# A change to a kernel

A Trainium2 kernel in Tile for eight cores. Each change is traced through the code before it is run; then its result is given, and at the end why.

## The inputs

From the reference program:

~~~python
kernel_name = 'mk_recurrent_d1_jaxref_r4_bee71b'
~~~

The reference program's inputs, by name, type and shape, before any split over the cores:

~~~text
L0_attn_x: bfloat16 [8, 512, 512]
L0_attn_W_in: bfloat16 [2048, 512]
L0_attn_conv_w: bfloat16 [1024, 1, 4]
L0_attn_conv_b: bfloat16 [1024]
L0_attn_W_x: bfloat16 [33, 1024]
L0_attn_A_log: bfloat16 [1024, 16]
L0_attn_dt_bias: bfloat16 [1024]
L0_attn_out_W: bfloat16 [512, 1024]
L0_attn_D: bfloat16 [1024]
L0_ffn_ln1_w: bfloat16 [512]
L0_ffn_ln2_w: bfloat16 [512]
L0_ffn_Wq: bfloat16 [512, 512]
L0_ffn_Wk: bfloat16 [512, 512]
L0_ffn_Wv: bfloat16 [512, 512]
L0_ffn_Wo: bfloat16 [512, 512]
L0_ffn_A: bfloat16 [512, 16]
L0_ffn_B: bfloat16 [16, 2048]
L0_ffn_W_in_base: bfloat16 [2048, 512]
L0_ffn_W_up_base: bfloat16 [2048, 512]
L0_ffn_W_down: bfloat16 [512, 2048]
~~~

## The kernel

This version passes the check below. Parts that the changes do not touch are left out, as marked.

~~~python
import contextlib
import concourse.bass as bass
import concourse.tile as tile
from concourse import mybir
F32 = mybir.dt.float32
BF = mybir.dt.bfloat16
OP = mybir.AluOpType
ACT = mybir.ActivationFunctionType
AX = mybir.AxisListType
GROUP = [list(range(8))]
def input_shard_spec():
    return {"L0_attn_x": (("core_a", "core_b", "hbm"), None, None)}
def kernel(tc, ins, outs):
    nc = tc.nc
    out = outs[0]
    x_in = ins["L0_attn_x"]
    PE, DVE, SC, GP, SP = nc.tensor, nc.vector, nc.scalar, nc.gpsimd, nc.sync
    TC = 64
    NCH = 512 // TC
    NSTEP = NCH * 4
    NEG = -1e30
    SAFE = 60.0
    with contextlib.ExitStack() as es:
        cp = es.enter_context(tc.sbuf_pool(name="cp", bufs=1))
        wp = es.enter_context(tc.sbuf_pool(name="wp", bufs=2))
        pmm = es.enter_context(tc.psum_pool(name="pmm", bufs=4))
        parg = es.enter_context(tc.psum_pool(name="parg", bufs=1))
        es.enter_context(tc.manual_schedule())
        pend = []
        live = [0]
        done = set()
        def pop1():
            n, fn, key, _ = pend.pop(0)
            fn()
            done.add(key)
            live[0] -= n
        def mm_tile(shape, dt=F32):
            while live[0] >= 4:
                if pend:
                    pop1()
                else:
                    late.pop(0)()
            live[0] += 1
            return pmm.tile(shape, dt, name="mm", tag="mm")
        def after(fn, key=None, n=1, act=False):
            pend.append((n, fn, key, act))
        def need(*keys):
            while any(k in keys for _, _, k, _ in pend):
                pop1()
        def flush():
            while pend:
                pop1()
        late = []
        HALF = "half"
        def after2(act_fn, dve_fn, key=None):
            def second():
                dve_fn()
                live[0] -= 1
                done.add(key)
            def first():
                if act_fn is not None:
                    act_fn()
                late.append(second)
            pend.append((0, first, None, True))
        def half_start():
            todo = late[:]
            late.clear()
            for fn in todo:
                fn()
            flush()
        def t1k(dt=BF, shape=(128, 512)):
            return wp.tile(list(shape), dt, name="t1k", tag="t1k", bufs=5)
        def t1p():
            return wp.tile([128, 512], BF, name="t1p", tag="t1p", bufs=3)
        x_sb = cp.tile([128, 4, 512], BF, name="x_sb")
        xv = x_in[0].rearrange("(tt p) d -> p tt d", p=128)
        SP.dma_start(out=x_sb[:, 0, :], in_=xv[:, 0, :])
        cw = cp.tile([128, 8, 4], BF, name="cw")
        SC.dma_start(out=cw[:], in_=ins["L0_attn_conv_w"][:, 0, :].rearrange("(j p) k -> p j k", p=128))
        winx = cp.tile([128, 4, 1024], BF, name="winx", tag="W0")
        winz = cp.tile([128, 4, 1024], BF, name="winz", tag="W1")
# ... lines 82 to 84 left out
        wx_n = cp.tile([33, 1024], BF, name="wx_n", tag="qk")
        SC.dma_start(out=wx_n[:], in_=ins["L0_attn_W_x"][:, :])
        al = wp.tile([128, 8, 16], BF, name="al", bufs=1)
        SC.dma_start(out=al[:], in_=ins["L0_attn_A_log"][:, :].rearrange("(j g) s -> g j s", g=128))
        cbm = cp.tile([128, 1024], BF, name="cbm", tag="w2")
        DVE.memset(cbm[:], 0.0)
        SC.dma_start(out=cbm[0:1, :], in_=ins["L0_attn_conv_b"][:].unsqueeze(0))
        dtb = wp.tile([128, 8], BF, name="dtb", bufs=1)
        SC.dma_start(out=dtb[:], in_=ins["L0_attn_dt_bias"][:].rearrange("(p j) -> p j", p=128))
        dcol = cp.tile([128, 8], BF, name="dcol")
        SP.dma_start(out=x_sb[:, 1:4, :], in_=xv[:, 1:4, :])
        SP.dma_start(out=dcol[:], in_=ins["L0_attn_D"][:].rearrange("(j p) -> p j", p=128))
        ln1 = cp.tile([128, 4], BF, name="ln1")
        ln2 = cp.tile([128, 4], BF, name="ln2")
        SP.dma_start(out=ln1[:], in_=ins["L0_ffn_ln1_w"][:].rearrange("(k p) -> p k", p=128))
        SP.dma_start(out=ln2[:], in_=ins["L0_ffn_ln2_w"][:].rearrange("(k p) -> p k", p=128))
        lnf = cp.tile([128, 2, 4], F32, name="lnf")
        setup = cp.tile([128, 3, 128], F32, name="setup")
        identf = setup[:, 0, :]
        ident = cp.tile([128, 128], BF, name="ident")
        GP.memset(identf, 1.0)
        GP.affine_select(out=identf, in_=identf, compare_op=OP.is_equal, fill=0.0, base=0,
                         pattern=[[-1, 128]], channel_multiplier=1)
        GP.tensor_copy(ident[:], identf)
        negm = cp.tile([128, 128], BF, name="negm")
# ... lines 110 to 112 left out
        negt = cp.tile([128, 128], BF, name="negt")
# ... lines 114 to 117 left out
        ones = cp.tile([128, 128], BF, name="ones")
# ... lines 119 to 121 left out
        xs = cp.tile([128, 8, 515], BF, name="xs", tag="B1")
        DVE.memset(xs[:, :, 0:3], 0.0)
        abuf = []
        for i in range(3):
            a = cp.tile([128, 32, TC], F32, name=f"abuf{i}")
            DVE.memset(a[:, :, 0:1], 0.0)
            abuf.append(a)
        mlo = cp.tile([128, 1], F32, name="mlo")
        DVE.tensor_reduce(mlo[:], setup[:, 0, 1::32], AX.X, OP.add)
        maskj = cp.tile([128, 8], F32, name="maskj")
        maskh = cp.tile([128, 8], BF, name="maskh")
        DVE.tensor_reduce(maskj[:], identf.rearrange("p (s j) -> p j s", j=8), AX.X, OP.add)
        DVE.tensor_scalar(maskh[:], maskj[:], 0.5, None, OP.mult)
        cmz = cp.tile([128, 66 * 32], BF, name="cmz")
        mv = cp.tile([128, 4, 2], F32, name="mv")
        rs = cp.tile([128, 2, 4], F32, name="rs")
        mhalf = cp.tile([128, 2, 4], F32, name="mhalf")
        DVE.memset(mhalf[:], -0.5)
        xnT = cp.tile([128, 4, 512], BF, name="xnT", tag="xnT")
        h1T = cp.tile([128, 4, 512], BF, name="h1T")
        bm = h1T[:].rearrange("p k t -> p (k t)")
        h2T = cp.tile([128, 4, 512], BF, name="h2T")
        def ln_stats(lo, hi):
            for tt in range(lo, hi):
                st = wp.tile([128, 6], F32, name="st")
                DVE.bn_stats(st[:], x_sb[:, tt, :])
                DVE.bn_aggr(mv[:, tt, :], st[:])
            DVE.tensor_scalar(rs[:, 0, lo:hi], mv[:, lo:hi, 1], 1e-5, None, OP.add)
            DVE.tensor_scalar(rs[:, 1, lo:hi], mv[:, lo:hi, 1], 1.0 + 1e-6, 1e-11, OP.mult, OP.add)
            GP.tensor_tensor(rs[:, :, lo:hi], rs[:, :, lo:hi], mhalf[:, :, lo:hi], OP.pow)
        def xn_tile(tt, w):
            xn = t1k()
            DVE.tensor_scalar(xn[:], x_sb[:, tt, :], mv[:, tt, 0:1], rs[:, w, tt:tt + 1], OP.subtract, OP.mult)
            return xn
        def xnT_tile(tt, xn):
            pt = mm_tile([128, 4, 128], BF)
            for k in range(4):
                PE.transpose(pt[:, k, :], xn[:, k * 128:(k + 1) * 128], ident[:])
            after(lambda: DVE.tensor_copy(xnT[:, :, tt * 128:(tt + 1) * 128], pt[:]), "xnT")
        cdiag = cp.tile([128, 8, 4, 128], BF, name="cdiag", tag="B2")
        cwf = cp.tile([128, 8, 4], F32, name="cwf")
        def cdiag_dve(j):
            for k in range(4):
                DVE.tensor_scalar(cdiag[:, j, k, :], ident[:], cwf[:, j, k:k + 1], None, OP.mult)
# ... lines 166 to 181 left out
        e3 = wp.tile([128, 3, 128], BF, name="e3", bufs=1)
# ... lines 183 to 185 left out
        atr = cp.tile([128, 4, 8, 128], BF, name="atr")
        ad = nc.dram_tensor("a_rows", [3, 128, 128], BF)
# ... lines 188 to 191 left out
        ddiag = cp.tile([128, 8, 128], BF, name="ddiag")
        dcf = cp.tile([128, 8], F32, name="dcf")
# ... lines 194 to 198 left out
        wxT = cp.tile([128, 8, 33], BF, name="wxT")
        wrep = cp.tile([128, 2, 8, 128], BF, name="wrep", tag="na")
# ... lines 201 to 216 left out
        dts = wp.tile([128, 1], F32, name="dts", bufs=1)
# ... lines 218 to 221 left out
        dtm = cp.tile([128, 1], F32, name="dtm")
        acol = cp.tile([128, 128], F32, name="acol")
        def dt_consts():
            pm = mm_tile([128, 129])
            PE.matmul(pm[:, 0:1], onesm, dts[:], start=True, stop=True)
            PE.transpose(pm[:, 1:129], efm, identf)
            DVE.tensor_copy(dtm[:], pm[:, 0:1])
            DVE.tensor_scalar(acol[:], pm[:, 1:129], -1.0, None, OP.mult)
            live[0] -= 1
        ln_stats(1, 4)
        xns = [xn_tile(tt, 0) for tt in range(1, 4)]
        scratch = [nc.dram_tensor(f"xsc{c}", [8, 128, TC], BF) for c in range(NCH)]
        sz = cp.tile([128, 8, 512], BF, name="sz")
        st_ = [dict() for _ in range(4)]
        def inproj():
            need("xnT")
            for j in range(8):
                p = mm_tile([128, 384])
                for k in range(4):
                    PE.matmul(p[:], winx[:, k, j * 128:(j + 1) * 128], xnT[:, k, 128:512],
                              start=(k == 0), stop=(k == 3))
                after(lambda j=j, p=p: SC.copy(xs[:, j, 131:515], p[:]), f"xs{j // 4}", act=True)
                yield 0.8
        def zproj(lo, hi):
            need("xnT")
            for j in range(lo, hi):
                p = mm_tile([128, 512])
                for k in range(4):
                    PE.matmul(p[:], winz[:, k, j * 128:(j + 1) * 128], xnT[:, k, :],
                              start=(k == 0), stop=(k == 3))
                th = t1k()
                after2(lambda p=p, th=th: SC.activation(th[:], p[:], ACT.Tanh, scale=0.5),
                       lambda j=j, p=p, th=th: DVE.scalar_tensor_tensor(sz[:, j, :], th[:], 1.0, p[:], OP.add, OP.mult),
                       ("sz", j))
                yield 1.0
        def conv(P):
            xc = cp.tile([128, 8, 128], BF, name=f"xc{P}")
            st_[P]["xc"] = xc
            for jh in range(2):
# ... lines 261 to 270 left out
                def store(ccs):
                    for cc in ccs:
                        SP.dma_start(out=scratch[P * 2 + cc][:, :, :].rearrange("j g t -> g j t"),
                                     in_=xc[:, :, cc * TC:(cc + 1) * TC])
                if P == 0:
                    def c(jh=jh, pf=pf, xo=xo, store=store):
                        SC.activation(xo, pf, ACT.Silu, scale=2.0)
                        if jh == 1:
                            store((0,))
                    after(c)
                else:
                    th = t1k()
                    def d(jh=jh, pf=pf, xo=xo, th=th, store=store):
                        DVE.scalar_tensor_tensor(xo, th[:], 1.0, pf, OP.add, OP.mult)
                        if jh == 1:
                            store((0, 1))
                    after2(lambda pf=pf, th=th: SC.activation(th[:], pf, ACT.Tanh), d, ("xc", P, jh))
                yield 2.0
        def pqs(Ps):
            for P in Ps:
# ... lines 291 to 298 left out
                cb = cp.tile([128, 128], BF, name=f"cb{P}")
                bdt = cp.tile([128, 128], BF, name=f"bdt{P}")
                st_[P].update(cb=cb, bdt=bdt)
                def c2(P, pb, vm):
                    dt = wp.tile([128, 128], F32, name="dt")
                    DVE.tensor_tensor(dt[:], pb[:, 0, :], vm[:], OP.max)
                    dh = wp.tile([128, 128], BF, name="dh")
                    DVE.tensor_copy(dh[:], dt[:])
                    rr = cp.tile([128, 128], BF, name=f"rr{P}")
                    DVE.scalar_tensor_tensor(rr[:], dh[:], mlo[:], dt[:], OP.mult, OP.subtract)
                    DVE.tensor_tensor(st_[P]["bdt"][:], pb[:, 1, :], dt[:], OP.mult)
                    a0 = cp.tile([128, 2, 128], BF, name=f"a0{P}")
                    for cc in range(2):
                        SC.activation(a0[:, cc, :], acol[:], ACT.Exp, scale=dt[:, cc * TC:cc * TC + 1])
                    st_[P].update(rr=rr, a0=a0)
                    st_[P][f"done{P}"] = True
                def c(P=P, pq=pq, cb=cb, c2=c2):
                    vm = wp.tile([128, 128], F32, name="vm")
                    pb = t1k(F32, (128, 2, 128))
                    DVE.tensor_scalar(vm[:], pq[:, 0, :], dtm[:], 30.0, OP.add, OP.min)
                    if P == 0:
                        DVE.tensor_scalar(pb[:, 0, :], pq[:, 0, :], dtm[:], None, OP.add)
                    else:
                        SC.activation(pb[:, 0, :], pq[:, 0, :], ACT.Identity, bias=dtm[:])
                    if P != 3:
                        SC.preload_act_table_set("natural_log_exp_and_others")
                    SC.activation(vm[:], vm[:], ACT.Exp)
                    SC.activation(vm[:], vm[:], ACT.Ln, bias=1.0)
                    SC.copy(pb[:, 1, :], pq[:, 1, :])
                    SC.copy(cb[:], pq[:, 2, :])
                    late.append(lambda: c2(P, pb, vm))
                after(c, f"pq{P}")
                yield 1.6
        us, pas, hs = {}, {}, {}
        def uload(n):
            if n >= NSTEP:
                return
            c, pc = divmod(n, 4)
            if f"done{c // 2}" not in st_[c // 2]:
                run_until(c // 2)
            u = wp.tile([128, 32, TC], BF, name="u", bufs=4)
            SP.dma_start(out=u[:].rearrange("p g t -> p (g t)"),
                         in_=scratch[c][:, pc * 32:(pc + 1) * 32, :].rearrange("j g t -> j (g t)")
                         .unsqueeze(0).to_broadcast([16, 8, 32 * TC]))
            us[n] = u
        def umul(n, e, bs=(0, 1)):
# ... lines 345 to 350 left out
            for b in bs:
                ub = u[:, b * 16:b * 16 + 16, :]
                e.tensor_tensor(ub, ub, st_[P]["bdt"][:, cc * TC:(cc + 1) * TC].unsqueeze(1)
                                .to_broadcast([128, 16, TC]), OP.mult)
            if c > 0 and 1 in bs:
                tmp = wp.tile([128, 32], F32, name="tmp")
                GP.tensor_tensor(tmp[:], st_[P]["a0"][:, cc, gs], hs[c - 1][:, gs, TC - 1], OP.mult)
                GP.tensor_tensor(u[:, :, 0], u[:, :, 0], tmp[:], OP.add)
        def args(n):
            if n >= NSTEP:
                return
            c, pc = divmod(n, 4)
            P, cc = divmod(c, 2)
            pas[n] = [parg.tile([128, 8, TC], F32, name=f"arg{r}") for r in range(4)]
            for q in range(8):
                for r in range(4):
                    PE.matmul(pas[n][r][:, q, :], atr[32 * r:32 * r + 3, pc, q, :],
                              st_[P]["rr"][32 * r:32 * r + 3, cc * TC:(cc + 1) * TC], start=True, stop=True)
        def exps(n, b):
            if n >= NSTEP:
                return
            a = abuf[n % 3]
            for r in (2 * b, 2 * b + 1):
                SC.activation(a[:, r * 8:r * 8 + 8, 1:TC], pas[n][r][:, :, 1:TC], ACT.Exp)
        def scan(n, b):
            c, pc = divmod(n, 4)
            if c not in hs:
                hs[c] = wp.tile([128, 128, TC], BF, name="h")
            lo = pc * 32 + b * 16
            DVE.tensor_tensor_scan(hs[c][:, lo:lo + 16, :].rearrange("p g t -> p (g t)"),
                                   abuf[n % 3][:, b * 16:b * 16 + 16, :].rearrange("p g t -> p (g t)"),
                                   us[n][:, b * 16:b * 16 + 16, :].rearrange("p g t -> p (g t)"),
                                   0.0, OP.mult, OP.add)
        def cmz_write(c):
            P, cc = divmod(c, 2)
            (DVE if c == NCH - 1 else GP).tensor_tensor(cmz[:, 32:32 + 64 * 32].rearrange("p (t x) -> p t x", x=32)[:, :, 0:8],
                              st_[P]["cb"][:, cc * TC:(cc + 1) * TC].unsqueeze(2).to_broadcast([128, TC, 8]),
                              maskh[:].unsqueeze(1).to_broadcast([128, TC, 8]), OP.mult)
        def ycalc(c):
            P, cc = divmod(c, 2)
            S = st_[P]
            cz = cmz
            tsl = slice(cc * TC, (cc + 1) * TC)
            py = mm_tile([128, 4, 128])
            yT = wp.tile([128, 4, 128], BF, name="yT", bufs=1)
            h = hs[c]
            for s in range(4):
                for t4 in range(4):
                    for i in range(4):
                        t = s * 16 + i * 4 + t4
                        o = 32 + 32 * t - 8 * t4
                        PE.matmul(py[32 * i:32 * i + 32, s, :], cz[:, o:o + 32], h[:, :, t],
                                  start=(t4 == 0), stop=(t4 == 3), skip_group_check=True)
            after(lambda: SC.copy(yT[:], py[:]), f"yT{c}", act=True)
            yield 1.8
            yield HALF
            while ("sz", 7) not in done:
                yield HALF
            need(f"yT{c}")
            p2 = mm_tile([128, TC, 8])
            for s in range(4):
                PE.matmul(p2[:, s * 16:s * 16 + 16, :].rearrange("p t j -> p (t j)"), yT[:, s, :], ident[:],
                          start=True, stop=False, skip_group_check=True)
            for j in range(8):
                PE.matmul(p2[:, :, j], ddiag[:, j, :], S["xc"][:, j, tsl], start=False, stop=True,
                          skip_group_check=True)
            szc = sz[:, :, c * TC:(c + 1) * TC]
            after2(None, lambda: DVE.tensor_tensor(szc, p2[:].rearrange("p t j -> p j t"), szc, OP.mult), f"yg{c}")
            yield 0.7
        g2 = cp.tile([128, 4, 512], BF, name="g2", tag="xnT")
        W = {}
        def outproj(t0, n, tag):
            P, o = divmod(t0, 128)
            p = mm_tile([128, 512])
            for j in range(8):
                PE.matmul(p[0:n, :], sz[:, j, t0:t0 + n], W["owT"][:, j, :], start=(j == 0), stop=(j == 7))
            fin = t1k()
            fo = t1k()
            live[0] -= 1
            DVE.tensor_tensor(fin[0:n, :], p[0:n, :], g2[o:o + n, P, :], OP.mult)
            DVE.tensor_tensor(fo[0:n, :], fin[0:n, :], x_sb[o:o + n, P, :], OP.add)
            ev = cp.tile([128, 8, 512], BF, name="ev", tag=tag)
# ... lines 433 to 438 left out
        def out_ready():
            if not pieces:
                return False
            t0, n, _ = pieces[0]
            ks = [f"yg{c}" for c in range(t0 // TC, (t0 + n) // TC)] + [f"g2{t0 // 128}"]
            return all(k in done for k in ks)
        def load_z():
            for q in range(2):
                SP.dma_start_transpose(winz[:, :, q * 512:(q + 1) * 512], W_in[1024 + q * 512:1536 + q * 512, :])
        def load_qk(w):
            if w == 0:
                W["wqkT"] = cp.tile([128, 2, 4, 512], BF, name="wqkT", tag="C1")
            SP.dma_start_transpose(W["wqkT"][:, w, :, :], ins[("L0_ffn_Wq", "L0_ffn_Wk")[w]][:, :])
        def load_vo():
            W["wvo"] = cp.tile([128, 2, 4, 512], BF, name="wvo", tag="C2")
            SP.dma_start(out=W["wvo"][:, 0, :, :], in_=ins["L0_ffn_Wv"][:, :].rearrange("(k p) d -> p k d", p=128))
            SP.dma_start(out=W["wvo"][:, 1, :, :], in_=ins["L0_ffn_Wo"][:, :].rearrange("(k p) d -> p k d", p=128))
            W["am"] = cp.tile([128, 4, 16], BF, name="am")
            SP.dma_start(out=W["am"][:], in_=ins["L0_ffn_A"][:, :].rearrange("(k p) r -> p k r", p=128))
        def htrans():
            xh = xn_tile(0, 1)
            for tt in range(4):
                nxt = xn_tile(tt + 1, 1) if tt < 3 else None
                if tt % 2 == 0:
                    yield HALF
                pt = mm_tile([128, 4, 128], BF)
                for k in range(4):
                    PE.transpose(pt[:, k, :], xh[:, k * 128:(k + 1) * 128], ident[:])
                xh = nxt
                sl = slice(tt * 128, (tt + 1) * 128)
                after(lambda pt=pt, sl=sl: SC.copy(h2T[:, :, sl], pt[:]), "hTa", act=True)
                yield 1.0
            need("hTa")
            yield HALF
            for k in range(4):
                DVE.tensor_scalar(h1T[:, k, :], h2T[:, k, :], lnf[:, 0, k:k + 1], None, OP.mult)
                DVE.tensor_scalar(h2T[:, k, :], h2T[:, k, :], lnf[:, 1, k:k + 1], None, OP.mult)
            W["hT"] = True
        w2 = cp.tile([128, 4, 256], BF, name="w2", tag="w2")
        vw = cp.tile([128, 4, 16, 17], BF, name="vw", tag="na")
        woa = wp.tile([128, 4, 4, 16], BF, name="woa", bufs=1)
        qk = [None]
        def qkproj(w):
            if qk[0] is None:
                qk[0] = cp.tile([128, 2, 4, 512], BF, name="qk", tag="qk")
            for m in range(4):
                p = mm_tile([128, 512])
                for k in range(4):
                    PE.matmul(p[:], W["wqkT"][:, w, k, m * 128:(m + 1) * 128], h1T[:, k, :],
                              start=(k == 0), stop=(k == 3))
                after(lambda m=m, p=p: SC.copy(qk[0][:, w, m, :], p[:]), "qk", act=True)
                yield 1.0
        def woa_stage():
            wvo, am = W["wvo"], W["am"]
            pw = mm_tile([128, 4, 16])
            for e in range(4):
                for o in range(4):
                    PE.matmul(pw[:, e, :], wvo[:, 1, o, e * 128:(e + 1) * 128], am[:, o, :],
                              start=(o == 0), stop=(o == 3))
            GP.memset(woa[:], 0.0)
            GP.memset(vw[:, :, :, 16:17], 1.0)
            def c():
                for i in range(4):
                    SC.copy(woa[32 * i:32 * i + 32, :, i, :], pw[32 * i:32 * i + 32, :, :])
            after(c, "woa", act=True)
            yield 0.7
        def w2_stage():
            need("woa")
            for d in range(4):
                p = mm_tile([128, 4, 64])
                for e in range(4):
                    PE.matmul(p[:, e, :], W["wvo"][:, 0, e, d * 128:(d + 1) * 128],
                              woa[:, e, :, :].rearrange("p h r -> p (h r)"), start=True, stop=True)
                after(lambda d=d, p=p: SC.copy(w2[:, d, :], p[:].rearrange("p e m -> p (e m)")), "w2", act=True)
                yield 0.3
        def vw_stage():
            need("w2")
            for tt in range(4):
                p = mm_tile([128, 256])
                for k in range(4):
                    PE.matmul(p[:], h1T[:, k, tt * 128:(tt + 1) * 128], w2[:, k, :], start=(k == 0), stop=(k == 3))
                after(lambda tt=tt, p=p: SC.copy(vw[:, tt, :, 0:16], p[:].rearrange("p (h r) -> p h r", r=16)), "vw", act=True)
                yield 0.6
        scale = 1.0 / (32.0 ** 0.5)
        na_ = [None]
        def scores(ip, m, pts):
            need("qk")
            for kts in ((0,), (1,), (2, 3)):
                ps = [mm_tile([128, 512]) for _ in range(2)]
                o = 0
                for kt in kts:
                    n = 512 - 128 * kt
                    for i in range(2):
                        rows = slice(32 * (2 * ip + i), 32 * (2 * ip + i) + 32)
                        PE.matmul(ps[i][:, o:o + n], qk[0][rows, 1, m, kt * 128:(kt + 1) * 128],
                                  qk[0][rows, 0, m, kt * 128:512], start=True, stop=False, skip_group_check=True)
                    for i in range(2):
                        PE.matmul(ps[i][:, o:o + 128], ident[:], negm[:], start=False, stop=True,
                                  skip_group_check=True)
                    o += n
                def c(i, p, kts):
                    o = 0
                    for kt in kts:
                        n = 512 - 128 * kt
                        SC.activation(pts[:, i, kt, 0:n], p[:, o:o + n], ACT.Exp, scale=scale)
                        o += n
                    if i == 1 and kts[0] == 2:
                        late.append(lambda: W.update({("pt", ip, m): True}))
                for i in range(2):
                    after(lambda i=i, p=ps[i], kts=kts: c(i, p, kts), ("pt", ip, m), act=True)
                yield 1.0
        def pv(ip, m, pts):
            while ("pt", ip, m) not in W:
                yield HALF
            need("vw")
            p = mm_tile([128, 4, 2, 17])
            for qt in range(4):
                for i in range(2):
                    for kt in range(qt + 1):
                        o = (qt - kt) * 128
                        PE.matmul(p[:, qt, i, :], pts[:, i, kt, o:o + 128], vw[:, kt, m * 4 + 2 * ip + i, :],
                                  start=(kt == 0), stop=(kt == qt))
            def c():
                first = ip == 0 and m == 0
                rec = wp.tile([128, 4, 2], F32, name="rec")
                DVE.reciprocal(rec[:], p[:, :, :, 16])
                dst = acc if first else wp.tile([128, 4, 2, 16], F32, name="atmp", bufs=1)
                DVE.tensor_tensor(dst[:], p[:, :, :, 0:16], rec[:].unsqueeze(3).to_broadcast([128, 4, 2, 16]), OP.mult)
                if not first:
                    DVE.tensor_tensor(acc[:], acc[:], dst[:], OP.add)
            after2(None, c, ("pv", ip, m))
            yield 0.8
        NUP = 11
        def attn_scores():
            prev = []
            f = 0
            for g in range(8):
                ip, m = divmod(g, 4)
                pts = cp.tile([128, 2, 4, 512], BF, name="pts", tag="C2" if g % 2 else "C1")
                if len(prev) == 2:
                    yield from pv(*prev.pop(0))
                for k, cst in enumerate(scores(ip, m, pts)):
                    yield cst
                    if k != 1 and "hmfree" in W and f < NUP:
                        yield from up_f(f)
                        f += 1
                        if f == 10:
                            yield from call(load_w, 0, 0)
                prev.append((ip, m, pts))
            yield from pv(*prev.pop(0))
            yield from ups(f, f + 1)
            yield from pv(*prev.pop(0))
            W["nup"] = f + 1
        def ups(lo, hi):
            for f in range(lo, hi):
                yield from up_f(f)
                if f == 9:
                    yield from call(load_w, 0, 0)
        blk = cp.tile([128, 4, 16], BF, name="blk")
        nmx = cp.tile([16, 2], F32, name="nmx")
        flag = cp.tile([1, 1], mybir.dt.int32, name="flag")
        bmax = cp.tile([1, 1], F32, name="bmax")
        def new_hm(hf):
            if hm[hf] is None:
                hm[hf] = cp.tile([128, 8, 512], BF, name="hm", tag=("B1", "B2")[hf])
        def bound_stream():
            while "vw" not in W or "hmfree" not in W:
                yield HALF
            new_hm(1)
            GP.memset(blk[:], 0.0)
            for m in range(4):
                for i in range(4):
                    GP.memset(blk[32 * i:32 * i + 32, m, 4 * m + i:4 * m + i + 1], 1.0)
            for w in range(2):
                for mh in range(2):
                    late.append(lambda w=w, mh=mh: SC.activation(hm[1][:, w * 4 + mh * 2:w * 4 + mh * 2 + 2, :],
                                                                 qk[0][:, w, mh * 2:mh * 2 + 2, :], ACT.Square))
                    yield HALF
            for w in range(2):
                pb = mm_tile([16, 512])
                for m in range(4):
                    PE.matmul(pb[:], blk[:, m, :], hm[1][:, w * 4 + m, :], start=(m == 0), stop=(m == 3))
                after2(None, lambda w=w, pb=pb: DVE.tensor_reduce(nmx[:, w:w + 1], pb[:], AX.X, OP.max))
                yield 0.9
                yield HALF
            late.append(lambda: late.append(lambda: DVE.tensor_tensor(nmx[:, 0:1], nmx[:, 0:1], nmx[:, 1:2], OP.mult)))
            yield from halves(3)
            pf = mm_tile([1, 16])
            PE.matmul(pf[:], nmx[:, 0:1], identf[0:16, 0:16], start=True, stop=True)
            def c():
                DVE.tensor_reduce(bmax[:], pf[:], AX.X, OP.max)
                DVE.tensor_scalar(flag[:], bmax[:], (SAFE / scale) ** 2, None, OP.is_le)
            after2(None, c)
            yield 0.1
            yield from halves(2)
            W["bound"] = True
        def true_max_attention():
            half_start()
            half_start()
            safe = nc.values_load(flag[0:1, 0:1], min_val=0, max_val=1)
            with tc.If(safe < 1):
                for m in range(4):
                    for i in range(4):
                        rows = slice(32 * i, 32 * i + 32)
                        for qt in range(4):
                            n = (qt + 1) * 128
                            p = pmm.tile([128, 512], F32, name="mm", tag="mm")
                            if qt:
                                PE.matmul(p[:, 0:n - 128], qk[0][rows, 0, m, n - 128:n], qk[0][rows, 1, m, 0:n - 128],
                                          start=True, stop=True, skip_group_check=True)
                            PE.matmul(p[:, n - 128:n], qk[0][rows, 0, m, n - 128:n], qk[0][rows, 1, m, n - 128:n],
                                      start=True, stop=False, skip_group_check=True)
                            PE.matmul(p[:, n - 128:n], ident[:], negt[:], start=False, stop=True,
                                      skip_group_check=True)
                            mx = wp.tile([128, 1], F32, name="mx", bufs=1)
                            DVE.tensor_reduce(mx[:], p[:, 0:n], AX.X, OP.max)
                            DVE.tensor_scalar(mx[:], mx[:], -scale, None, OP.mult)
                            pr = t1k()
                            SC.activation(pr[:, 0:n], p[:, 0:n], ACT.Exp, scale=scale, bias=mx[:])
                            pt = pmm.tile([128, 4, 128], BF, name="mm", tag="mm")
                            for kt in range(qt + 1):
                                PE.transpose(pt[:, kt, :], pr[:, kt * 128:(kt + 1) * 128], ident[:])
                            prT = t1k()
                            DVE.tensor_copy(prT[:, 0:n], pt[:, 0:qt + 1, :].rearrange("p k t -> p (k t)"))
                            po = pmm.tile([128, 17], F32, name="mm", tag="mm")
                            for kt in range(qt + 1):
                                PE.matmul(po[:], prT[:, kt * 128:(kt + 1) * 128], vw[:, kt, m * 4 + i, :],
                                          start=(kt == 0), stop=(kt == qt))
                            rec = wp.tile([128, 4, 2], F32, name="rec")
                            DVE.reciprocal(rec[:, 0, 0:1], po[:, 16:17])
                            if m == 0 and i == 0:
                                DVE.tensor_scalar(acc[:, qt, 0, :], po[:, 0:16], rec[:, 0, 0:1], None, OP.mult)
                                DVE.memset(acc[:, qt, 1, :], 0.0)
                            else:
                                DVE.scalar_tensor_tensor(acc[:, qt, 0, :], po[:, 0:16], rec[:, 0, 0:1],
                                                         acc[:, qt, 0, :], OP.mult, OP.add)
        acc = cp.tile([128, 4, 2, 16], F32, name="acc")
        at = cp.tile([128, 4, 16], F32, name="at")
        md = cp.tile([128, 4, 16], BF, name="md")
        hac = cp.tile([128, 4, 16], F32, name="hac")
        mdT = cp.tile([128, 512], BF, name="mdT")
        def attn_end():
            am = W["am"]
            ha = mm_tile([128, 4, 16])
            for tt in range(4):
                for k in range(4):
                    PE.matmul(ha[:, tt, :], h2T[:, k, tt * 128:(tt + 1) * 128], am[:, k, :],
                              start=(k == 0), stop=(k == 3))
            after(lambda: SC.copy(hac[:], ha[:]), "hac", act=True)
            GP.memset(mdT[:], 0.0)
            f = W["nup"]
            while ("pv", 1, 3) not in done:
                if f < 16:
                    yield from ups(f, f + 1)
                    f += 1
                else:
                    yield HALF
            while "bound" not in W:
                yield HALF
            true_max_attention()
            DVE.tensor_tensor(at[:], acc[:, :, 0, :], acc[:, :, 1, :], OP.add)
            SC.activation(at[:], at[:], ACT.Tanh)
            late.append(lambda: (DVE.scalar_tensor_tensor(md[:], at[:], 0.1, hac[:], OP.mult, OP.mult), done.add("md")))
            while "md" not in done:
                if f < 16:
                    yield from ups(f, f + 1)
                    f += 1
                else:
                    yield HALF
            pt = mm_tile([16, 512], BF)
            for tt in range(4):
                PE.transpose(pt[:, tt * 128:(tt + 1) * 128], md[:, tt, :], ident[:])
            after(lambda: SC.copy(mdT[0:16, :], pt[:]), "mdT", act=True)
            yield 0.4
            yield from ups(f, 16)
            W["updone"] = True
        hm = [None, None]
        def load_w(which, hf):
            w = cp.tile([128, 4, 1024], BF, name="wgu", tag=("W0", "W1")[hf])
            nm = ("L0_ffn_W_in_base", "L0_ffn_W_up_base")[which]
            for q in range(2):
                SP.dma_start_transpose(w[:, :, q * 512:(q + 1) * 512],
                                       ins[nm][hf * 1024 + q * 512:hf * 1024 + (q + 1) * 512, :])
            W[which, hf] = w
        def load_bm():
            SP.dma_start(out=bm[0:16, :], in_=ins["L0_ffn_B"][:, :])
        def load_wd(hf):
            w = cp.tile([128, 8, 512], BF, name="wd", tag=("C1", "C2")[hf])
            SP.dma_start_transpose(w[:], ins["L0_ffn_W_down"][:, hf * 1024:(hf + 1) * 1024])
            W["wd", hf] = w
        def load_ow():
            W["owT"] = cp.tile([128, 8, 512], BF, name="owT", tag="qk")
            SP.dma_start_transpose(W["owT"][:], ins["L0_attn_out_W"][:, :])
        def up_f(f):
            new_hm(f // 8)
            fs = slice((f % 8) * 128, (f % 8 + 1) * 128)
            pu = mm_tile([128, 512])
            for k in range(4):
                PE.matmul(pu[:], W[1, f // 8][:, k, fs], h2T[:, k, :], start=(k == 0), stop=(k == 3))
            after(lambda: SC.mul(hm[f // 8][:, f % 8, :], pu[:], 0.5), act=True)
            yield 0.8
        def gate_f(f):
            need("mdT")
            fs = slice((f % 8) * 128, (f % 8 + 1) * 128)
            pg = mm_tile([128, 512])
            for k in range(4):
                PE.matmul(pg[:], W[0, f // 8][:, k, fs], h2T[:, k, :], start=(k == 0), stop=False)
            PE.matmul(pg[:], bm[:, f * 128:(f + 1) * 128], mdT[:], start=False, stop=True)
            th = t1k()
            def c():
                gt = t1p()
                DVE.scalar_tensor_tensor(gt[:], th[:], 1.0, pg[:], OP.add, OP.mult)
                hf = hm[f // 8][:, f % 8, :]
                (GP if f % 2 else DVE).tensor_tensor(hf, hf, gt[:], OP.mult)
            after2(lambda: SC.activation(th[:], pg[:], ACT.Tanh, scale=0.5), c, ("hm", f))
            yield 1.2
        def downs(tts):
            while ("hm", 15) not in done:
                yield HALF
            ps = []
            for tt in tts:
                xn = xn_tile(tt, 0)
                p = mm_tile([128, 512])
                for f in range(16):
                    PE.matmul(p[:], hm[f // 8][:, f % 8, tt * 128:(tt + 1) * 128], W["wd", f // 8][:, f % 8, :],
                              start=(f == 0), stop=False)
                    if f == 7:
                        yield 2.0
                PE.matmul(p[:], ident[:], xn[:], start=False, stop=True)
                ps.append(p)
                yield 2.0
            def c():
                for tt, p in zip(tts, ps):
                    SC.activation(g2[:, tt, :], p[:], ACT.Silu)
                    done.add(f"g2{tt}")
            after(c, n=len(tts), act=True)
            yield 0.0
        def call(fn, *a):
            fn(*a)
            yield 0.0
        def mark(P):
            need(f"pq{P}")
            st_[P][f"done{P}"] = True
            yield 0.0
        def halves(k):
            for _ in range(k):
                yield HALF
        def main_stream():
            yield from inproj()
            yield from conv(1)
            yield HALF
            yield from pqs([1])
            W["pq1"] = True
            yield from conv(2)
            yield from conv(3)
            W["hmfree"] = True
            yield HALF
            yield from pqs([2, 3])
        def attn_stream():
            while "pq1" not in W:
                yield HALF
            yield from htrans()
            yield from woa_stage()
            yield from qkproj(0)
            yield from w2_stage()
            yield from qkproj(1)
            yield from vw_stage()
            W["vw"] = True
            yield from attn_scores()
            yield from call(load_bm)
            yield from attn_end()
            yield from call(load_wd, 0)
            yield from call(load_wd, 1)
            yield from call(load_ow)
            for f in range(16):
                while (0, f // 8) not in W:
                    yield HALF
                yield from gate_f(f)
            yield from downs((0, 1))
            yield from downs((2, 3))
        def fill_stream():
            while "pq1" not in W:
                yield HALF
            yield from zproj(0, 8)
            W["z"] = True
            yield from call(load_w, 1, 0)
            yield from halves(2)
            yield from call(load_w, 1, 1)
            while "updone" not in W:
                yield HALF
            yield from call(load_w, 0, 1)
        y_streams = []
        bgs = [bound_stream(), fill_stream(), main_stream(), attn_stream()]
        dead = set()
        debt = [0.0]
        def pull(b):
            debt[0] = min(debt[0] + b, b)
            blocked = set()
            while debt[0] > 0:
                src = next((g for g in y_streams + bgs if id(g) not in dead and id(g) not in blocked), None)
                if src is None:
                    return
                if live[0] >= 4:
# ... lines 842 to 847 left out
                except StopIteration:
                    dead.add(id(src))
                    keep.append(src)
                    continue
                if cst == HALF:
                    blocked.add(id(src))
                else:
                    debt[0] -= cst
        keep = []
        def run_until(P):
            for _ in range(40):
                if f"done{P}" in st_[P]:
                    return
                half_start()
                pull(5.0)
            raise RuntimeError("prep not reached")
        for _ in conv(0):
            pass
# ... lines 866 to 885 left out
        BUD = 2.5
        extra = {0: load_z, 1: lambda: load_qk(0), 2: lambda: load_qk(1), 3: load_vo}
        for n in range(NSTEP):
            scan(n, 0)
# ... lines 890 to 917 left out
~~~

## The check

Each version is built for the chip and then run in the instruction-level simulator with its race detector on. The run must end, and the outputs must be finite and agree with the reference within bounds. A version can fail by a data race, a semaphore race, a deadlock, NaN or inf, wrong values, a read of memory that it has not written, or a refusal by the build. The simulator fills memory that was never written with NaN and refuses most reads of bytes that still belong to an earlier tile. Tile gives a tile its slot at its first write; tiles of one tag take their slots in the order in which the code first writes them, while other ready work may be reordered; a deadlock over slots is found when the kernel is built.

## Change 1, to the kernel above

~~~diff
--- before.py
+++ after.py
@@ -18,8 +18,9 @@
     TC = 64
     NCH = 512 // TC
     NSTEP = NCH * 4
-    NEG = -1e30
+    NEG = -1e18
     SAFE = 60.0
+    DOWN = 2.0 ** -64
     with contextlib.ExitStack() as es:
         cp = es.enter_context(tc.sbuf_pool(name="cp", bufs=1))
         wp = es.enter_context(tc.sbuf_pool(name="wp", bufs=2))
@@ -410,7 +411,7 @@
             p2 = mm_tile([128, TC, 8])
             for s in range(4):
                 PE.matmul(p2[:, s * 16:s * 16 + 16, :].rearrange("p t j -> p (t j)"), yT[:, s, :], ident[:],
-                          start=True, stop=False, skip_group_check=True)
+                          start=(s == 0), stop=False, skip_group_check=True)
             for j in range(8):
                 PE.matmul(p2[:, :, j], ddiag[:, j, :], S["xc"][:, j, tsl], start=False, stop=True,
                           skip_group_check=True)
@@ -479,6 +480,9 @@
         woa = wp.tile([128, 4, 4, 16], BF, name="woa", bufs=1)
         qk = [None]
         def qkproj(w):
+            while "hmfree" not in W:
+                yield HALF
+            new_hm(1)
             if qk[0] is None:
                 qk[0] = cp.tile([128, 2, 4, 512], BF, name="qk", tag="qk")
             for m in range(4):
@@ -486,7 +490,10 @@
                 for k in range(4):
                     PE.matmul(p[:], W["wqkT"][:, w, k, m * 128:(m + 1) * 128], h1T[:, k, :],
                               start=(k == 0), stop=(k == 3))
-                after(lambda m=m, p=p: SC.copy(qk[0][:, w, m, :], p[:]), "qk", act=True)
+                def c(m=m, p=p):
+                    SC.copy(qk[0][:, w, m, :], p[:])
+                    SC.activation(hm[1][:, w * 4 + m, :], p[:], ACT.Square)
+                after(c, "qk", act=True)
                 yield 1.0
         def woa_stage():
             wvo, am = W["wvo"], W["am"]
@@ -531,7 +538,8 @@
                     for i in range(2):
                         rows = slice(32 * (2 * ip + i), 32 * (2 * ip + i) + 32)
                         PE.matmul(ps[i][:, o:o + n], qk[0][rows, 1, m, kt * 128:(kt + 1) * 128],
-                                  qk[0][rows, 0, m, kt * 128:512], start=True, stop=False, skip_group_check=True)
+                                  qk[0][rows, 0, m, kt * 128:512], start=(o == 0), stop=False,
+                                  skip_group_check=True)
                     for i in range(2):
                         PE.matmul(ps[i][:, o:o + 128], ident[:], negm[:], start=False, stop=True,
                                   skip_group_check=True)
@@ -597,41 +605,41 @@
         blk = cp.tile([128, 4, 16], BF, name="blk")
         nmx = cp.tile([16, 2], F32, name="nmx")
         flag = cp.tile([1, 1], mybir.dt.int32, name="flag")
-        bmax = cp.tile([1, 1], F32, name="bmax")
+        fcol = cp.tile([128, 1], F32, name="fcol")
         def new_hm(hf):
             if hm[hf] is None:
                 hm[hf] = cp.tile([128, 8, 512], BF, name="hm", tag=("B1", "B2")[hf])
         def bound_stream():
-            while "vw" not in W or "hmfree" not in W:
-                yield HALF
-            new_hm(1)
             GP.memset(blk[:], 0.0)
             for m in range(4):
                 for i in range(4):
                     GP.memset(blk[32 * i:32 * i + 32, m, 4 * m + i:4 * m + i + 1], 1.0)
-            for w in range(2):
-                for mh in range(2):
-                    late.append(lambda w=w, mh=mh: SC.activation(hm[1][:, w * 4 + mh * 2:w * 4 + mh * 2 + 2, :],
-                                                                 qk[0][:, w, mh * 2:mh * 2 + 2, :], ACT.Square))
-                    yield HALF
+            while "qk" not in W:
+                yield HALF
+            need("qk")
+            def reduce_w(w, pb):
+                DVE.tensor_reduce(nmx[:, w:w + 1], pb[:], AX.X, OP.max)
+                if w == 1:
+                    DVE.tensor_tensor(nmx[:, 0:1], nmx[:, 0:1], nmx[:, 1:2], OP.mult)
+                    DVE.tensor_scalar(nmx[:, 1:2], nmx[:, 0:1], (SAFE / scale) ** 2, None, OP.is_gt)
             for w in range(2):
                 pb = mm_tile([16, 512])
                 for m in range(4):
                     PE.matmul(pb[:], blk[:, m, :], hm[1][:, w * 4 + m, :], start=(m == 0), stop=(m == 3))
-                after2(None, lambda w=w, pb=pb: DVE.tensor_reduce(nmx[:, w:w + 1], pb[:], AX.X, OP.max))
+                after2(None, lambda w=w, pb=pb: reduce_w(w, pb), ("nmx", w))
                 yield 0.9
-                yield HALF
-            late.append(lambda: late.append(lambda: DVE.tensor_tensor(nmx[:, 0:1], nmx[:, 0:1], nmx[:, 1:2], OP.mult)))
-            yield from halves(3)
-            pf = mm_tile([1, 16])
-            PE.matmul(pf[:], nmx[:, 0:1], identf[0:16, 0:16], start=True, stop=True)
+            while ("nmx", 1) not in done:
+                yield HALF
+            yield HALF
+            pf = mm_tile([128, 1])
+            PE.matmul(pf[:], setup[0:16, 1, :], nmx[:, 1:2], start=True, stop=True)
             def c():
-                DVE.tensor_reduce(bmax[:], pf[:], AX.X, OP.max)
-                DVE.tensor_scalar(flag[:], bmax[:], (SAFE / scale) ** 2, None, OP.is_le)
+                DVE.tensor_scalar(fcol[:], pf[:], 0.0, DOWN, OP.is_le, OP.max)
+                DVE.tensor_scalar(flag[:], pf[0:1, :], 0.0, None, OP.is_le)
+                DVE.tensor_scalar(qk[0][:, 0, :, :], qk[0][:, 0, :, :], fcol[:], None, OP.mult)
+                W["bound"] = True
             after2(None, c)
             yield 0.1
-            yield from halves(2)
-            W["bound"] = True
         def true_max_attention():
             half_start()
             half_start()
@@ -647,14 +655,14 @@
                                 PE.matmul(p[:, 0:n - 128], qk[0][rows, 0, m, n - 128:n], qk[0][rows, 1, m, 0:n - 128],
                                           start=True, stop=True, skip_group_check=True)
                             PE.matmul(p[:, n - 128:n], qk[0][rows, 0, m, n - 128:n], qk[0][rows, 1, m, n - 128:n],
-                                      start=True, stop=False, skip_group_check=True)
+                                      start=(qt == 0), stop=False, skip_group_check=True)
                             PE.matmul(p[:, n - 128:n], ident[:], negt[:], start=False, stop=True,
                                       skip_group_check=True)
                             mx = wp.tile([128, 1], F32, name="mx", bufs=1)
                             DVE.tensor_reduce(mx[:], p[:, 0:n], AX.X, OP.max)
-                            DVE.tensor_scalar(mx[:], mx[:], -scale, None, OP.mult)
+                            DVE.tensor_scalar(mx[:], mx[:], -scale / DOWN, None, OP.mult)
                             pr = t1k()
-                            SC.activation(pr[:, 0:n], p[:, 0:n], ACT.Exp, scale=scale, bias=mx[:])
+                            SC.activation(pr[:, 0:n], p[:, 0:n], ACT.Exp, scale=scale / DOWN, bias=mx[:])
                             pt = pmm.tile([128, 4, 128], BF, name="mm", tag="mm")
                             for kt in range(qt + 1):
                                 PE.transpose(pt[:, kt, :], pr[:, kt * 128:(kt + 1) * 128], ident[:])
@@ -693,8 +701,6 @@
                     f += 1
                 else:
                     yield HALF
-            while "bound" not in W:
-                yield HALF
             true_max_attention()
             DVE.tensor_tensor(at[:], acc[:, :, 0, :], acc[:, :, 1, :], OP.add)
             SC.activation(at[:], at[:], ACT.Tanh)
@@ -798,12 +804,14 @@
             while "pq1" not in W:
                 yield HALF
             yield from htrans()
+            yield from qkproj(0)
+            yield from qkproj(1)
+            W["qk"] = True
             yield from woa_stage()
-            yield from qkproj(0)
             yield from w2_stage()
-            yield from qkproj(1)
             yield from vw_stage()
-            W["vw"] = True
+            while "bound" not in W:
+                yield HALF
             yield from attn_scores()
             yield from call(load_bm)
             yield from attn_end()
@@ -819,10 +827,11 @@
         def fill_stream():
             while "pq1" not in W:
                 yield HALF
+            yield from call(load_w, 1, 0)
+            while "qk" not in W:
+                yield HALF
             yield from zproj(0, 8)
             W["z"] = True
-            yield from call(load_w, 1, 0)
-            yield from halves(2)
             yield from call(load_w, 1, 1)
             while "updone" not in W:
                 yield HALF
~~~

### Trace

1. Hunks in order.
   - Constants: `NEG` becomes -1e18 and `DOWN = 2**-64` is new.
   - `ycalc`: only the `s == 0` matmul into `p2` (one 2 KiB bank) has start.
   - `qkproj`: gate on `hmfree`, `new_hm(1)` (tag B2), and a Square from PSUM into `hm[1]`.
   - `scores`: start only at `o == 0`.
   - `bound_stream`: `fcol` [128,1] replaces `bmax`, `nmx[:,1:2]` becomes a 0/1 flag, `pf` is [128,1], and q is scaled in place.
   - `true_max_attention`: start only at `qt == 0` for the diagonal block, and the scale is divided by `DOWN`.
   - `attn_end`: the wait on `bound` goes. `attn_stream`: new order, with the wait before the scores.
   - `fill_stream`: `load_w(1,0)` comes before `zproj`, and `zproj` waits for `qk`.

2. `p2` is [128,64,8] F32, 512 columns, exactly one bank. Does `start=False` at s=1..3 add to stale data? The Trainium skill's PSUM page says a first_mm matmul clears the written-bits of the whole bank over the quadrants it writes. At s=0 the output covers 128 partitions, so all 512 columns are clear. Columns 128:256, 256:384 and 384:512 are then overwritten and their bits set. The `ddiag` matmuls (j=0..7, column stride 8) add everywhere. By that rule the old form lost the bits of s=0..2 before `ddiag`, so the new form is the sound one. A simulator that cleared only the written columns would turn this into stale sums; that remains as residual risk.

3. `scores`: kts (0,) and (1,) have only o=0. For (2,3), kt=2 has n=256 with start, and kt=3 has o=256, n=128 without start, into bits cleared by kt=2. The `negm` matmul at o=256 adds after it. The sum is right. In the fallback, qt=0 starts on its only block. For qt=1..3 the first matmul writes 0:n-128 with start, the diagonal block overwrites clear bits, and `negt` adds.

4. `qkproj` and tag B2. Can `hm[1]` be written while `cdiag` is still needed? `W["hmfree"] = True` follows `yield from conv(3)`, the last conv call, so no later conv reads `cdiag`. Conv's body is partly left out. `hm[1]` has columns w*4+m = 0..7, all written by eight Squares. `up_f(8)` would overwrite them, but it runs from `attn_scores`, now behind `bound`, and `bound` follows the `blk` matmuls. Closed by `while "bound" not in W`.

5. Who fills `hm[1]` before the `blk` matmuls? `W["qk"]` is set after the last yield of `qkproj(1)`, when the last closures may still be in `pend`. `need("qk")` pops them all, copy and Square together. Square reads PSUM on ScalarE, which is legal, and the copy and Square are on one engine. The tile is released from `live` after both.

6. Flag chain. `reduce_w(0)` writes column 0 and `reduce_w(1)` column 1, then the product goes to column 0 and `is_gt` to column 1. `late` keeps that order. `("nmx", 1)` is added by `second` under the key given, so the wait ends. `pf` takes `setup[0:16, 1, :]` ([16,128] F32) and `nmx[:, 1:2]` ([16,1] F32), giving [128,1], so shapes fit. The writer of `setup[:,1,:]` is left out. With all flags zero, any finite content gives pf = 0. `fcol = max(1.0, 2^-64) = 1.0` and `flag = 1`. The q scaling by 1.0 leaves bf16 values unchanged.

7. Does the scaling reach q before the scores read it? `W["bound"] = True` is set inside `c` after the DVE write is issued, and `attn_scores` comes later in code. Tile orders the read after that write. `flag` is also written there, so dropping the wait in `attn_end` is covered.

8. Range. scale/DOWN = 0.177 × 1.84e19 = 3.3e18; times -1e18 it is -3.3e36, inside fp32. On the fast path exp(-1.8e17) is 0.

9. Can streams lock? `bound_stream` waits for `qk`. That needs `hmfree`, which `main_stream` reaches without waiting on attn or fill. `fill_stream` waits for `qk` only. `attn_stream` waits for `bound`, which needs only half starts. No cycle is seen.

10. Weights. `load_w(1,0)` takes W0 from `winx`. Its reader `inproj` is finished before `pq1`, which fill waits for. `load_w(1,1)` takes W1 after `zproj`'s reads of `winz`. Is W[1,1] set before `up_f(8)`? Fill comes before attn in `bgs`, `zproj` yields no HALF, and the scores have to wait halves for `bound`. Up to f=8 several more score units pass. Closed.

11. Tag `na`: `vw` is first written in `woa_stage`, now even later than before, after `qkproj`. `g2` takes the `xnT` slot in `downs`, long after `zproj`. `wqkT` (C1) and `wvo` (C2) have their last readers before `attn_scores` writes `pts`.

12. Delay of `zproj`. `ycalc(0)` holds `yT` (bufs=1) until `("sz", 7)` is done. Could `ycalc(1)` write `yT` first? By costs, z now ends after roughly 47 units instead of about 22. At about 5 units per step that would be near n=9, while chunk 1's scan ends at n=7. If both generators stood in `y_streams`, `pull` would block the first on HALF and run the second; its copy to `yT` would precede the first's reads, which is a slot deadlock. The lines that append to `y_streams` and the pulls in the loop are left out. The danger is real but not shown by printed lines.

13. `t1k` (bufs=5): `zproj` holds at most four `th`, since `live` counts each until `second` runs. The late `pb` tiles of `pqs([2,3])` are consumed at a half start, before z begins. Space: `fcol` replaces `bmax`, and growth is negligible.

14. Weighing. No printed line gives a certain failure. The riskiest new access is the `hm[1]` Square with its early read by `blk`, closed by `need("qk")` and the `hmfree` gate. What remains is the `yT` slot under the later z (D) and the bank-wide clear on which `start=(s == 0)` rests (F). The forecast is a pass with moderate confidence.

Verdict before the run: it passes the check (chance of passing: 62 in 100).

### Result

The version deadlocked.

~~~text
concourse.bass_interp.DeadlockException: Deadlock detected!
Tile u_1841 (needed by I-1842, InstDMACopy from kernel.py::341) is waiting for a slot of tag 'u' (without tag= or offset=, a tile's tag is its name) of pool 'wp' (bufs=4); all of that tag's slots are held by u_1421, u_1507, u_1681, u_1763.
Tile yT_1604 (needed by I-1677, InstTensorCopy from kernel.py::405) is waiting for a slot of tag 'yT' (without tag= or offset=, a tile's tag is its name) of pool 'wp' (bufs=1); all of that tag's slots are held by yT_1098.
Tile arg2_1699 (needed by I-1703, InstMatmult from kernel.py::368) is waiting for a slot of tag 'arg2' (without tag= or offset=, a tile's tag is its name) of pool 'parg' (bufs=1); all of that tag's slots are held by arg2_1565.
If the tiles on a line above must be live at the same time, raise bufs= for their tag or give some of them another tag.
Core 0, ins I-1678, InstActivation from kernel.py::375 deadlocked waiting for instruction I-1677, InstTensorCopy from kernel.py::405 to start in instruction I-1678
Core 0, ins I-1679, InstActivation from kernel.py::375 deadlocked waiting for instruction I-1678, InstActivation from kernel.py::375 to start in instruction I-1679
Core 0, ins I-1696, InstActivation from kernel.py::254 deadlocked waiting for instruction I-1679, InstActivation from kernel.py::375 to start in instruction I-1696
Core 0, ins I-1704, InstMatmult from kernel.py::368 deadlocked waiting for instruction I-1703, InstMatmult from kernel.py::368 to start in instruction I-1704
Core 0, ins I-1705, InstMatmult from kernel.py::368 deadlocked waiting for instruction I-1704, InstMatmult from kernel.py::368 to start in instruction I-1705
Core 0, ins I-1708, InstMatmult from kernel.py::368 deadlocked waiting for instruction I-1707, InstMatmult fro
~~~

## Trying a fix

Step 12 found this fault: `yT_1604`, needed by the copy I-1677, wants the only `yT` slot, still held by `yT_1098`, whose reads wait for `("sz", 7)`. The wait on `qk` before `zproj(0, 8)` set it off; a repair can let z run from `pq1` again.

~~~diff
--- before.py
+++ after.py
@@ -829,6 +829,4 @@
                 yield HALF
             yield from call(load_w, 1, 0)
-            while "qk" not in W:
-                yield HALF
             yield from zproj(0, 8)
             W["z"] = True
~~~

With the wait gone, `zproj` again precedes the rest of `main_stream`, as in the passing kernel, so `("sz", 7)` should be in `done` before `ycalc(1)` copies into `yT`. No tile is added and the early `load_w(1, 0)` still follows `inproj`. The bound stays ahead of the scores. The remaining risk is that attention, now later than in the passing kernel, hits a left-out deadline, or that the new flag chain or start flags hide a second fault. Chance of passing: 72 in 100.

The patched version passed the check.

The run confirms that without the wait on `qk` before `zproj(0, 8)` the deadlock is gone; it was not run on a chip. It cures the fault for the check, and gives up the placing of `zproj` behind the q and k projections. More slots for `yT` would be another place to mend. That z is done before `ycalc(1)` copies was a guess at left-out pulls. `yT` still has no guard of its own.

## Why change 1 failed

A slot is taken at first write, and first writes of one tag keep code order, as the check's text says. The reads that free `yT` come in `ycalc` only after `while ("sz", 7) not in done: yield HALF`. A generator parked there goes into `blocked`, and `pull` takes the next stream. Before the change, nothing in the printed lines but the early end of `zproj` kept a second `ycalc` from emitting its copy ahead of those reads. The lines that append to `y_streams` are left out, so that two were parked is read from the message.

The later ScalarE instructions queue behind the stalled copy: the `exps` activations (line 375) and a Tanh of `zproj` (line 254, I-1696), which shows that z was unfinished when the second copy was emitted. The waits for `arg2` and `u` slots are probably consequences: the exps that would release the arg tiles and feed the scans cannot start.

On a chip. The build stops while the instructions are being ordered, so no program exists and nothing reaches a chip.

The trace in hindsight. Step 12 found the right tile and order, then left it open: "The danger is real but not shown by printed lines." Step 14 kept it as a residue under a forecast of a pass. The lines that append to `y_streams` are left out, so the number of chunks parked was not provable, but the printed code gave strong evidence: `bufs=1`, the `("sz", 7)` gate, `pull` passing over blocked streams, and z moved behind `qk`. Step 12's own estimate, z ending near n=9 with chunk 1 scanned by n=7, pointed to the failure.

Step 9 said "No cycle is seen" after looking only at flags between streams, not at slots held by a parked generator. Its claim that `bound` needs only half starts also omits that `bound_stream` needs `mm_tile` slots and matmul work. Its "`fill_stream` waits for `qk` only" leaves out the waits on `pq1` and `updone`.

Step 13 counted the `th` tiles of `zproj` against `t1k`; the like count for `yT`, begun in step 12, was not turned into a verdict.

To carry over. When a change delays the event that a parked generator waits for, count how many generators can have written a tile of one tag before the first reads its own, and compare that with `bufs`.
